# A change to a kernel

A Trainium2 kernel in raw Bass. Each change is traced through the code before it is run; then its result is given, and at the end why.

## The inputs

The reference program's inputs, by name, type and shape:

~~~text
x: float32 [6250, 128]
src: int32 [100000]
dst: int32 [100000]
edge_attr_32: float32 [100000, 32]
edge_weight: float32 [100000]
L0_gnn_W1: float32 [128, 128]
L0_gnn_b1: float32 [128]
L0_gnn_W2: float32 [128, 1]
L0_gnn_b2: float32 [1]
L0_gnn_W4: float32 [128, 128]
L0_gnn_b4: float32 [128]
L1_gnn_W0: float32 [128, 128]
L1_gnn_b0: float32 [128]
L1_gnn_W1: float32 [128, 128]
L1_gnn_b1: float32 [128]
L1_gnn_attention: float32 [2, 4, 32]
L1_gnn_scale: float32 [2, 4, 32]
L1_gnn_offset: float32 [2, 4, 32]
L2_gnn_Wq: float32 [128, 128]
L2_gnn_bq: float32 [128]
L2_gnn_Wk: float32 [128, 128]
L2_gnn_bk: float32 [128]
L2_gnn_Wv: float32 [128, 128]
L2_gnn_bv: float32 [128]
L2_gnn_We: float32 [32, 8]
L2_gnn_be: float32 [8]
L2_gnn_Wo: float32 [128, 128]
L2_gnn_bo: float32 [128]
L2_gnn_ln1_g: float32 [128]
L2_gnn_ln1_b: float32 [128]
L2_gnn_W1: float32 [128, 512]
L2_gnn_b1: float32 [512]
L2_gnn_W2: float32 [512, 128]
L2_gnn_b2: float32 [128]
L2_gnn_ln2_g: float32 [128]
L2_gnn_ln2_b: float32 [128]
L3_gnn_W1: float32 [128, 128]
L3_gnn_a_src1: float32 [4, 32]
L3_gnn_a_dst1: float32 [4, 32]
L3_gnn_b1: float32 [128]
L3_gnn_W2: float32 [128, 128]
L3_gnn_a_src2: float32 [4, 32]
L3_gnn_a_dst2: float32 [4, 32]
L3_gnn_b2: float32 [128]
~~~

## The kernel

This version passes the check below. Parts that the changes do not touch are left out, as marked.

~~~python
import concourse.bass as bass
from concourse import mybir
from contextlib import ExitStack
F32 = mybir.dt.float32
I32 = mybir.dt.int32
BF16 = mybir.dt.bfloat16
ALU = mybir.AluOpType
ACT = mybir.ActivationFunctionType
AX = mybir.AxisListType
N = 6250
E = 100000
D = 128
P = 128
CH = 784
EP = P * CH
B = 14
NG = CH // B
# ... lines 18 to 27 left out
M0 = 20
ZS = 3
ROW = 132
ITEM = 138
TURN = {0: 0, 2: 1, 3: 2, 4: 3}
HEADS = [1, 4, 8, 4, 4]
HD1 = [129, 33, 17, 33, 33]
FW = [h * d for h, d in zip(HEADS, HD1)]
GW = [256, 136, 264, 136, 136]
VO = [128, 0, 128, 0, 0]
SW = [129, 136, 144, 136, 136]
ZW = [ROW, ROW, ROW, 4, 4]
GMAX, SMAX = max(GW), max(SW)
BIAS = ["L0_gnn_b1", "L0_gnn_W2", "L0_gnn_b4", "L1_gnn_b0", "L1_gnn_b1", "att", "scale0", "scale1",
# ... lines 42 to 44 left out
class Steps:
    def __init__(self, sem, start=0):
        self.sem, self.count = sem, start
    def add(self, by=1):
        self.count += by
    def value(self):
        return self.count
def build(nc, a, out):
    with ExitStack() as ctx:
        def sb(name, shape, dt=F32):
            return ctx.enter_context(nc.sbuf_tensor(name, shape, dt))
        def sem(name):
            return ctx.enter_context(nc.semaphore(name))
# ... lines 58 to 71 left out
        rows = sb("rows", [P, 2 * B * GMAX])
        dstf = sb("dstf", [P, 2, B, ROW])
        sums = sb("sums", [P, 2 * B * SMAX])
        msg = sb("msg", [P, B * max(FW)])
# ... lines 76 to 79 left out
        cont = sb("cont", [P, CH])
# ... lines 81 to 85 left out
        bias = sb("bias", [P, len(BIAS), D])
# ... lines 87 to 112 left out
        wt = sb("wt", [P, 2, B])
# ... lines 114 to 117 left out
        fixr = sb("fixr", [P, SMAX])
        fixm = sb("fixm", [P, 4, 8])
        fixk = sb("fixk", [P, 16])
        zrow = sb("zrow", [P, ROW])
# ... lines 122 to 209 left out
        srows = [rows[:, k * (B + 1) * ITEM:(k + 1) * (B + 1) * ITEM].rearrange("p (b k) -> p b k", k=ITEM) for k in range(3)]
        attrT = rows[:, 3 * (B + 1) * ITEM:3 * (B + 1) * ITEM + 512]
        exqs = [rows[:, 6760 + k * 64:6760 + k * 64 + 4 * (B + 1)] for k in range(2)]
        ssums = [sums[:, 0:B * 136], sums[:, B * 136:2 * B * 136], dflat[:, 1792:1792 + B * 136]]
        psA = ctx.enter_context(nc.psum_tensor("psA", [P, 4096], F32))
        psMf = psA[:, 0:2048]
        psM = psMf.rearrange("p (a b) -> p a b", b=512)
# ... lines 217 to 223 stand in the diff
        chain_exq = psA[:, 2048:2048 + 4 * (B + 1)]
        held = psA[:, 2048:2048 + B * D].rearrange("p (b d) -> p b d", d=D)
        heldS = psA[:, 0:B * ROW].rearrange("p (b d) -> p b d", d=ROW)
        seen_at = 2048
        seenf = psA[:, seen_at:seen_at + CH]
        seen = seenf.rearrange("p (w b) -> p w b", b=16)
        earlier = psA[:, seen_at + CH:seen_at + CH + P]
        nodep = psA[:, seen_at + CH + P:seen_at + CH + P + 1]
        lowg = psA[:, seen_at + CH + P + 1:seen_at + CH + P + 1 + 7 * B]
        RANKS = [(0, 10, 3072), (10, B, 3584)]
        cells = psA[:, 3968:3968 + NB]
# ... lines 235 to 241 stand in the diff
        mmH = psMf[:, 0:KB * D].rearrange("p (b d) -> p b d", d=D)
        mmA = psMf[:, KB * D:KB * (D + 8)].rearrange("p (b d) -> p b d", d=8)
# ... lines 244 to 260 left out
        sorted_landed = [sem(f"sorted_landed{k}") for k in range(3)]
        sorted_used = sem("sorted_used")
# ... lines 263 to 268 stand in the diff
        zeroed = sem("zeroed")
        slim_zeroed = sem("slim_zeroed")
# ... lines 271 to 289 left out
        hist_used = sem("hist_used")
# ... lines 291 to 295 left out
        built = sem("built")
        prefix_done = sem("prefix_done")
# ... lines 298 to 304 stand in the diff
        ends1_ready = sem("ends1_ready")
        ends1_T = sem("ends1_T")
# ... lines 307 to 315 left out
        dve_step = sem("dve_step")
        idx_staged = sem("idx_staged")
        rows_landed = [sem(f"rows_landed{s}") for s in range(2)]
        rows_used = sem("rows_used")
        dst_landed = [sem(f"dst_landed{s}") for s in range(2)]
        dst_used = sem("dst_used")
# ... lines 322 to 329 left out
        sums_saved = [sem(f"sums_saved{s}") for s in range(2)]
# ... lines 331 to 374 left out
        zfirst_in = sem("zfirst_in")
        slim_in = sem("slim_in")
        outp = sem("outp")
        def bb(name):
            return BIAS.index(name)
# ... lines 380 to 391 left out
        FIRST_LOADS = 6
        LOADS = len(BIAS) - 2 + 5 + 10 + 4
# ... lines 394 to 400 stand in the diff
                          (dst_used, 2), (attr_turned, 2), (attr_copied, 1), (ebias_done, 1), (ebias_kept, 1),
                          (dhist_used, 2), (built, 2)):
# ... lines 403 to 441 left out
            wide = spread_wide.rearrange("(p c) d -> p c d", c=CH)
            for g in range(NG):
                sp.dma_start(wide[:, g * B:(g + 1) * B, :].rearrange("p b d -> p (b d)"), zeros).then_inc(zeroed, 16)
            sp.wait_ge(zero_tile, 5)
            chunks(ew, "edge_weight", ew_in)
            sp.dma_start(spread_slim.rearrange("(p c) d -> p (c d)", c=CH), sums[:, 0:CH * 4]).then_inc(slim_zeroed, 16)
            sp.dma_start(attr_tail[LASTV:CH, :].rearrange("(p r) d -> p (r d)", p=32), sums[0:32, 0:(CH - LASTV) // 32 * 32]).then_inc(attr_ready, 16)
# ... lines 449 to 468 left out
            def edge_features(g):
                s = g % 2
                sp.wait_ge(attr_turned, g + 1)
                at = bass.ds(g * (B * 32), B * 32)
                for lo, hi in SPLIT:
                    sp.dma_start(attr[lo:hi, s, :], a["edge_attr_32"][lo * CH:hi * CH, :].rearrange("(p c) d -> p (c d)", c=CH)[:, at]).then_inc(attr_landed[s], 16)
                sp.dma_start(attr[P - 1:P, s, :], attr_tail.rearrange("(p c) d -> p (c d)", p=1)[:, at]).then_inc(attr_landed[s], 16)
            for ph in range(6):
                if ph < 5:
                    for g in range(KG if ph else 0):
# ... lines 479 to 482 left out
                        sp.dma_start(dst_table[ph].rearrange("(b p) w -> p b w", p=P)[:, grp(g), :],
                                     zslot(ph, g)[:, 0:KB * ZW[ph]].rearrange("p (b w) -> p b w", b=KB)).then_inc(dtab_saved, 16)
# ... lines 485 to 504 left out
                view = spread[ph].rearrange("(p c) d -> p c d", c=CH)
# ... lines 506 to 509 left out
                if ZW[ph] == 4:
                    sp.dma_start(dflat[:, 0:CH * 4], view.rearrange("p c d -> p (c d)")).then_inc(slim_in, 16)
                if ZW[ph] == ROW:
                    for g in range(NG):
                        sp.wait_ge(dst_used, g + 1 + ph * NG)
                        sp.dma_start(dstf[:, g % 2, :, :].rearrange("p b d -> p (b d)"),
                                     view[:, g * B:(g + 1) * B, :].rearrange("p b d -> p (b d)")).then_inc(dst_landed[g % 2], 16)
# ... lines 517 to 536 left out
        def _(pool):
# ... lines 538 to 549 left out
            pool.memset(sums[:, :], 0.0).then_inc(zeros_ready, 1)
# ... lines 551 to 581 left out
            for ph in range(6):
# ... lines 583 to 587 left out
                ahead = 4 if ph == 3 else 3
# ... lines 589 to 601 left out
                pool.indirect_dma_start(zrow[:, 0:ZW[ph]], None, dst_table[ph][:, :],
                                        bass.IndirectOffsetOnAxis(ap=fixi[:, 0:1], axis=0)).then_inc(zfirst_in, 16)
# ... lines 604 to 616 left out
                else:
                    pool.wait_ge(tab_saved, 16 * KG * (TURN[ph] + 1))
                    for it in range(IT):
                        for s in range(2):
                            g = it * 2 + s
                            pool.wait_ge(idx_staged, g + (1 + TURN[ph] * (NG + 2)))
                            pool.wait_ge(rows_used, g + (1 + TURN[ph] * NG))
                            if g == 1 and ph < 3:
                                spreads_landed()
                            for j in range(B):
                                at = (s * B + j) * GW[ph]
                                pool.indirect_dma_start(rows[:, at:at + GW[ph]], None, table[ph][:, :],
                                                        bass.IndirectOffsetOnAxis(ap=idx[:, s, j:j + 1], axis=0)).then_inc(rows_landed[s], 16)
                    for s in range(2):
                        pool.wait_ge(sums_saved[s], 16 + 16 * IT * (TURN[ph] + 1))
# ... lines 632 to 636 left out
                pool.indirect_dma_start(states[ph][:, :], bass.IndirectOffsetOnAxis(ap=fixi[:, k:k + 1], axis=0),
                                        fixr[:, 0:SW[ph]], None).then_inc(fix_out, 16)
                pool.wait_ge(fix_out, 16 * (ph + 1))
        @block.tensor
        def _(pe):
# ... lines 642 to 655 left out
            pe.matmul(dcells, ident[:, :], zrow[:, 0:NB], start=False, stop=True, skip_group_check=True).then_inc(dhist_done, 1)
# ... lines 657 to 665 left out
            for g in range(M0):
# ... lines 667 to 669 left out
                m.then_inc(hist_used, 1)
# ... lines 671 to 679 left out
                    m = pe.matmul(psX[:, 256 + c:257 + c], W1[:, c * P:(c + 1) * P], lncol[:, 1:2], start=True, stop=True)
                m.then_inc(shift_done, 1)
# ... lines 682 to 687 stand in the diff
            def source_bases():
                pe.wait_ge(base_asked, 1)
# ... lines 690 to 716 left out
            for ph in range(5):
                def turn_x(tile, ready, count):
# ... lines 719 to 721 left out
                    pe.wait_ge(n_xT, xt.value())
# ... lines 723 to 741 left out
                if ph == 3:
                    pe.wait_ge(bias3f_ready, 1)
                    project(0)
                    for k in range(KG):
                        turn_x(x1s[k % 2], x1_ready, k + 1)
                        for i in range(8):
                            if i >= 2:
                                gel.add()
                                pe.wait_ge(n_gelu, gel.value())
# ... lines 751 to 759 left out
                        pe.wait_ge(n_gelu, gel.value())
# ... lines 761 to 767 left out
                for g in range(KG if ph != 3 else 0):
# ... lines 769 to 777 left out
                    if ph:
                        x.add()
                        pe.wait_ge(n_x, x.value())
                    turn(KB, lambda b: t1[:, b, 0:D] if ph else X[:, g * KB + b, :]).then_inc(n_t, 1)
                    xt.add()
                    pe.wait_ge(n_xT, xt.value())
# ... lines 784 to 797 left out
                if ph == 1:
# ... lines 799 to 803 left out
                    for it in range(IT):
                        for s in range(2):
                            g = it * 2 + s
                            pe.wait_ge(attr_landed[s], it * 48 + 48)
# ... lines 808 to 818 left out
                            m.then_inc(ebias_done, 1)
                H, F, d1 = HEADS[ph], FW[ph], HD1[ph]
# ... lines 821 to 826 stand in the diff
                pe.wait_ge(st_diag, ph)
                for k in range(H // 4):
# ... lines 829 to 840 left out
        def _(act):
# ... lines 842 to 854 left out
            def save_first_tables(g):
# ... lines 856 to 858 left out
                act.dma_start(dst_table[0].rearrange("(b p) w -> p b w", p=P)[:, grp(g), :],
                              zslot(0, g)[:, 0:KB * ZW[0]].rearrange("p (b w) -> p b w", b=KB)).then_inc(dtab_saved, 16)
            act.wait_ge(endsT_ready, 1)
            act.activation(endT, psX[0:NB, 128:128 + P], ACT.Copy).then_inc(ends_copied, 1)
            def low_digits():
                act.wait_ge(lowT_done, 1)
                act.activation(lowT[:, 0:4, :].rearrange("r b c -> r (b c)"), psT[0:LB, 0:512], ACT.Copy)
                act.activation(lowT[:, 4:7, :].rearrange("r b c -> r (b c)"), psT[0:LB, 512:7 * P], ACT.Copy).then_inc(lowT_copied, 1)
            def source_ends():
                act.wait_ge(ends1_T, 1)
                act.wait_ge(ends_saved, 16)
                act.activation(endT, psT[0:NB, 0:P], ACT.Copy).then_inc(ends1_copied, 1)
            def payloads():
# ... lines 872 to 874 left out
                for g in range(NG):
                    s, ce = g % 2, slice(g * B, (g + 1) * B)
                    act.wait_ge(dst_used, 2 + NG + g + 1)
# ... lines 878 to 881 left out
                    act.activation(payload[:, s, :, ROW:ROW + 4], heldS[:, :, D:ROW], ACT.Copy).then_inc(held_copied, 1)
                    act.activation(payload[:, s, :, ITEM - 2], ew[:, ce], ACT.Copy)
                    act.activation(payload[:, s, :, ITEM - 1], src[:, ce], ACT.Copy).then_inc(payload_ready, 1)
            def sorted_pass():
# ... lines 886 to 898 left out
                for g in range(NG):
# ... lines 900 to 902 left out
                    act.activation(attrT[0:64, 3 * P:4 * P], psT[0:64, 3 * P:4 * P], ACT.Copy).then_inc(attr_copied, 1)
# ... lines 904 to 912 left out
            for ph in range(6):
                def turned(how=ACT.Copy):
                    t.add()
                    act.wait_ge(n_t, t.value())
# ... lines 917 to 921 left out
                def call(o_ap, i_ap, f, **kw):
                    aq.add()
                    act.wait_ge(n_act, aq.value())
# ... lines 925 to 944 left out
                def evict(g):
# ... lines 946 to 953 left out
                    act.activation(msg[:, 0:KB * D].rearrange("p (b d) -> p b d", d=D), mm256[:, :, 0:D], ACT.Relu).then_inc(n_evict, 1)
# ... lines 955 to 959 left out
                def features(g):
# ... lines 961 to 967 left out
                    if ph == 4:
# ... lines 969 to 972 left out
                        act.activation(aux[:, grp(g), 0:D], mm256[:, :, 0:D], ACT.Copy).then_inc(own_kept, 1)
# ... lines 974 to 981 left out
                    if ph in (1, 2):
                        act.activation(X[:, grp(g), :], t1[:, :, 0:D], ACT.Copy).then_inc(n_kept, 1)
                def keep(g):
                    turned()
                    act.activation(X[:, grp(g), :], yq, ACT.Copy).then_inc(n_kept, 1)
                if ph == 3:
                    turned()
                    inner(0)
                    for k in range(KG):
                        turned()
                        for i in range(8):
# ... lines 993 to 995 left out
                            act.wait_ge(n_ff, ff.value())
                            act.activation(hT[:, i // 2, i % 2 * 448:(i % 2 + 1) * 448], psM[:, 2 + i % 2, 0:448], ACT.Gelu,
                                           scale=1.0, bias=b1c[:, i // 2:i // 2 + 1]).then_inc(n_gelu, 1)
# ... lines 999 to 1023 left out
                if ph == 5:
                    normed(KG - 1)
                    continue
                H, d1, F, W = HEADS[ph], HD1[ph], FW[ph], SW[ph]
                if ph == 1:
                    payloads()
                    sorted_pass()
                else:
# ... lines 1032 to 1037 stand in the diff
                if ph >= 3:
# ... lines 1039 to 1056 stand in the diff
                            act.activation((chain_exq if ph >= 3 else exq)[:, 0:n], df[:, 0:n], ACT.Exp).then_inc(weights_ready, 1)
                            act.wait_ge(sums_saved[s], it * 16 + (16 + 16 * IT * TURN[ph]))
                            mx3, sc3, nf3 = (t[:, 0:n].rearrange("p (h b) -> p h b", h=H) for t in (mx, sc, nf))
                            S3 = sums[:, s * B * W:(s + 1) * B * W].rearrange("p (b w) -> p b w", b=B)
                            m = act.activation(S3[:, :, F:F + H].rearrange("p b h -> p h b"), mx3[:, :, 1:B + 1], ACT.Copy)
                            if g < NG - 1:
                                act.activation(sc3[:, :, 0], mx3[:, :, B], ACT.Copy)
                                m = act.activation(nf3[:, :, 1:B + 1], cont[:, (g + 1) * B:(g + 2) * B].unsqueeze(1).to_broadcast([P, H, B]),
                                                   ACT.Copy, scale=BIG, bias=-BIG)
                            m.then_inc(next_ready, 1)
# ... lines 1067 to 1072 stand in the diff
                                chain_gates(g + 1)
                            act.wait_ge(states_turned, g + 1 + (ph - 3) * NG)
                        if ph:
                            act.wait_ge(next_ready, g + 1 + TURN[ph] * NG - NG)
                        act.dma_start(states[ph][0:EP, :].rearrange("(p c) w -> p c w", c=CH)[:, bass.ds(g * B, B), :].rearrange("p b w -> p (b w)"),
                                      sums[:, s * B * W:(s + 1) * B * W]).then_inc(sums_saved[s], 16)
# ... lines 1079 to 1090 left out
        def _(dve):
            st = Steps(dve_step)
            def link(ins):
                ins.then_inc(dve_step, 1)
                st.add()
                dve.wait_ge(dve_step, st.value())
            def note(ins):
                ins.then_inc(dve_step, 1)
                st.add()
            def tell(ins, steps):
                ins.then_inc(steps.sem, 1)
                steps.add()
                dve.wait_ge(steps.sem, steps.value())
            def tt(o_, a_, b_, op):
                return dve.tensor_tensor(o_, a_, b_, op)
# ... lines 1106 to 1109 left out
            def cp(o_, a_):
                return dve.tensor_scalar(o_, a_, 1.0, None, ALU.mult)
            def stt(o_, a_, s_, b_, op0, op1):
                return dve.scalar_tensor_tensor(o_, a_, s_, b_, op0, op1)
# ... lines 1114 to 1134 left out
            for g in range(NG):
# ... lines 1136 to 1138 left out
                tt(dhotH[s], dhighb[:, ce].unsqueeze(1).to_broadcast([P, NB, B]), numbers[:, 0:NB, :], ALU.is_equal).then_inc(dhist_ready, 1)
# ... lines 1140 to 1183 left out
            def mark_sources(g):
                ce = slice(g * B, (g + 1) * B)
                tt(hotS, lowb[:, ce].unsqueeze(1).to_broadcast([P, P, B]), numbers, ALU.is_equal)
                tt(hotSH, highb[:, ce].unsqueeze(1).to_broadcast([P, NB, B]), numbers[:, 0:NB, :], ALU.is_equal).then_inc(hist_ready, 1)
# ... lines 1188 to 1213 left out
            def source_bases():
                dve.wait_ge(hist_used, NG)
# ... lines 1216 to 1228 left out
            def hold_row(holds, g, j):
                if j:
                    dve.wait_ge(hold_step, holds.value())
                elif g:
                    dve.wait_ge(held_copied, g)
                    dve.wait_ge(dst_landed[g % 2], 16 + 16 * IT + 16 * (g // 2))
# ... lines 1235 to 1238 left out
                if j < B - 1:
                    m.then_inc(hold_step, 1)
                    holds.add()
                else:
                    m.then_inc(dst_used, 1)
            def build(g):
# ... lines 1245 to 1251 left out
                dve.wait_ge(dve_step, st.value())
                link(tt(same[s], lows[s], lowg[:, g % 7 * B:(g % 7 + 1) * B].unsqueeze(2).to_broadcast([P, B, P]), ALU.is_equal))
                tt(same[s], same[s], earlier.unsqueeze(1).to_broadcast([P, B, P]), ALU.mult).then_inc(built, 1)
                dve.wait_ge(built, g + 3)
            def place_edges(holds, g):
# ... lines 1257 to 1273 left out
                dve.wait_ge(dve_step, st.value())
                note(red(spot[:, :], picked))
                if held_next:
                    hold_row(holds, g + 1, 2)
                dve.wait_ge(dve_step, st.value())
                if g >= 2:
                    dve.wait_ge(sort_out[s], 16 * B * (g // 2))
                cp(place[:, s, :], spot[:, :]).then_inc(place_ready, 1)
                if held_next:
                    for j in range(3, B):
                        hold_row(holds, g + 1, j)
                dve.wait_ge(place_ready, g + 1)
            def sort_edges():
                holds = Steps(hold_step, (B - 1) * NG)
                dve.memset(payload[:, :, :, 0:ROW].rearrange("p s b (h d) -> p (s b) h d", d=33)[:, :, :, 32:33], 1.0).then_inc(ones_ready, 1)
                link(dve.memset(seenf, 0.0))
                link(cp(earlier, tmpm))
                dve.tensor_copy(nodep, nodef[:, 0:1]).then_inc(sort_open, 1)
                dve.wait_ge(sort_open, 1)
# ... lines 1293 to 1296 left out
                dve.wait_ge(zfirst_in, 32)
                dve.wait_ge(dst_landed[0], 16 + 16 * IT)
                for j in range(B):
                    hold_row(holds, 0, j)
                dve.wait_ge(dst_used, 2 + NG + 1)
                for g in range(NG):
                    place_edges(holds, g)
                    dve.wait_ge(dst_used, 2 + NG + min(g + 2, NG))
# ... lines 1305 to 1308 left out
            for g in range(M0):
                s, ce = g % 2, slice(g * B, (g + 1) * B)
                if g >= 2:
                    dve.wait_ge(hist_used, g - 1)
                tt(dhotL[s], lowb[:, ce].unsqueeze(1).to_broadcast([P, P, B]), numbers, ALU.is_equal)
                tt(dhotH[s], highb[:, ce].unsqueeze(1).to_broadcast([P, NB, B]), numbers[:, 0:NB, :], ALU.is_equal).then_inc(hist_ready, 1)
            dve.wait_ge(hist_used, M0)
# ... lines 1316 to 1338 left out
            def ask(ins):
# ... lines 1340 to 1342 left out
                dve.wait_ge(n_actd, ad.value())
# ... lines 1344 to 1357 left out
            def take_spread():
                ad.add()
                dve.wait_ge(n_actd, ad.value())
                link(dve.reciprocal(small[:, 10, 0:KB], small[:, 1, 0:KB]))
                stt(small[:, 9, 0:KB], spreadv[:, :, 0], -1.0, small[:, 10, 0:KB], ALU.mult, ALU.mult).then_inc(n_norm, 1)
            def norm(t, tmp, h, o_, last=None):
# ... lines 1364 to 1371 left out
                m = tt(h4(o_, h), h4(t, h), sm(1, h).unsqueeze(3).to_broadcast(full), ALU.mult)
                if last is None:
                    link(m)
                else:
                    tell(m, last)
            def sorted_pass():
                H, d1, F, W = 4, 33, ROW, 136
                n = H * (B + 1)
                e3 = ebuf[:, :].rearrange("p (h c) -> p h c", c=CH)
                fs = Steps(front_step)
                accs = Steps(acc_step, (B - 1) * NG)
                def hb(ap):
                    return ap[:, 0:n].rearrange("p (h b) -> p h b", h=H)
                def front(ins):
                    ins.then_inc(front_step, 1)
                    fs.add()
                def fronted():
                    dve.wait_ge(front_step, fs.value())
# ... lines 1390 to 1410 left out
                def below_max(g):
                    fronted()
                    tt(df[:, 0:n], sc[:, 0:n], mx[:, 0:n], ALU.subtract).then_inc(scores_ready, 1)
# ... lines 1414 to 1418 left out
                def weigh(g):
                    e3x = hb(exqs[g % 2])[:, :, 1:B + 1]
                    dve.wait_ge(weights_ready, NG + g + 1)
                    tt(e3x, e3x, srows[g % 3][:, 1:B + 1, ITEM - 2].unsqueeze(1).to_broadcast([P, H, B]), ALU.mult).then_inc(weighed, 1)
                def messages(g):
                    eq = hb(exqs[g % 2])
                    Sp = ssums[(g - 1) % 3][:, (B - 1) * W:B * W]
# ... lines 1426 to 1428 left out
                    tt(msgp[:, 0:AR * F].rearrange("p (b h d) -> p b h d", b=AR, h=H), h4(srows[g % 3][:, 1:AR + 1, 0:F], H),
                       eq[:, :, 1:AR + 1].rearrange("p h b -> p b h").unsqueeze(3).to_broadcast([P, AR, H, d1]), ALU.mult).then_inc(sorted_used, 1)
# ... lines 1431 to 1434 left out
                def add_row(g, j):
                    S3 = ssums[g % 3].rearrange("p (b w) -> p b w", w=W)
                    if j:
                        dve.wait_ge(acc_step, accs.value())
                    if j == AR:
                        dve.wait_ge(tail_scaled, g + 1)
                    prev = S3[:, j - 1, 0:F] if j else fixr[:, 0:F]
                    m = stt(S3[:, j, 0:F], prev, cg[:, g % 2, j:j + 1], psA[:, msg_at[j]:msg_at[j] + F], ALU.mult, ALU.add)
                    if j < B - 1:
                        m.then_inc(acc_step, 1)
# ... lines 1445 to 1447 left out
                def edge_bias(g):
                    dve.wait_ge(ebias_done, g + 2)
                    tt(e3[:, :, g * B:(g + 1) * B], psX[:, 0:8 * B].rearrange("p (b h) -> p h b", h=8),
                       beb[:, :].unsqueeze(2).to_broadcast([P, 8, B]), ALU.add).then_inc(ebias_kept, 1)
# ... lines 1452 to 1509 left out
            for ph in range(6):
# ... lines 1511 to 1519 left out
                if ph > 0:
                    H, d1, F = HEADS[ph - 1], HD1[ph - 1], FW[ph - 1]
# ... lines 1522 to 1529 left out
                def inner(g):
                    x1 = x1s[g % 2]
                    mm.add()
                    dve.wait_ge(n_mm, mm.value())
                    tell(tt(x1, mmO, X[:, grp(g), :], ALU.add), pr)
                    spread_of(x1)
                def outer_first(g):
                    dve.wait_ge(x1_ready, g + 1)
                    dve.wait_ge(n_kept, kp.value())
# ... lines 1539 to 1558 left out
                def features(g, first=False):
# ... lines 1560 to 1563 left out
                    if ph in (1, 2) and not first or ph in (2, 4) and first:
                        dve.wait_ge(n_kept, kp.value())
# ... lines 1566 to 1613 left out
                def tables(g):
                    Ag = aux[:, grp(g), 0:D]
                    mm.add()
                    dve.wait_ge(n_evict, g + 1) if ph == 1 else dve.wait_ge(n_mm, mm.value())
# ... lines 1618 to 1692 left out
                if ph == 0:
                    first_edges()
                    dve.memset(cont[:, 0:1], 0.0).then_inc(chains_ready, 1)
# ... lines 1696 to 1709 left out
                H, d1, F, W, V = HEADS[ph], HD1[ph], FW[ph], SW[ph], VO[ph]
# ... lines 1711 to 1713 left out
                if ZW[ph] == 4:
                    dve.wait_ge(slim_in, 16 * (ph - 2))
                    dve.wait_ge(zfirst_in, 16 * (ph + 1))
                    z = dflat[:, 0:CH * 4].rearrange("p (c h) -> p c h", h=4)
                    link(cp(z[:, 0, :], zrow[:, 0:4]))
# ... lines 1719 to 1724 stand in the diff
                    link(dve.memset(sums[:, (2 * B - 1) * W:2 * B * W], 0.0))
# ... lines 1726 to 1733 stand in the diff
                ru = Steps(rows_used, 2 + NG * TURN.get(ph, 0))
# ... lines 1735 to 1743 stand in the diff
                    s = g % 2
                    prev = held[:, j - 1, :] if j else held[:, B - 1, :]
                    if j:
                        dve.wait_ge(hold_step, holds.value())
                    if first and j == 0:
                        m = cp(held[:, 0, :], zrow[:, 0:D])
                    else:
                        m = stt(held[:, j, :], prev, same_chain(g)[:, j:j + 1], dstf[:, s, j, 0:D], ALU.mult, ALU.add)
                    if j < B - 1:
                        m.then_inc(hold_step, 1)
                        holds.add()
                    else:
                        m.then_inc(dst_used, 1)
                        du.add()
                def turned_messages(g, G3, Sp):
# ... lines 1759 to 1763 left out
                    note(tt(by_feature[:, :, :, 0], Sp[:, 0:F].rearrange("p (h d) -> p h d", h=H), eq[:, :, 0].unsqueeze(2).to_broadcast([P, H, d1]), ALU.mult))
                    dve.wait_ge(gates_ready, g + 1 + (ph - 3) * NG)
                    tell(tt(by_feature[:, :, :, 1:B + 1].rearrange("p h d b -> p b h d"), h4(G3[:, :, 0:F], H),
# ... lines 1767 to 1772 stand in the diff
                        ahead = not (last and s)
                        G3 = rows[:, s * B * GW[ph]:(s + 1) * B * GW[ph]].rearrange("p (b w) -> p b w", b=B)
                        S3 = sums[:, s * B * W:(s + 1) * B * W].rearrange("p (b w) -> p b w", b=B)
                        Sp = sums[:, ((2 - s) * B - 1) * W:(2 - s) * B * W]
                        ce = bass.ds(g * B, B)
# ... lines 1778 to 1786 stand in the diff
                            link(ts(wt[:, s, :], ex[:, s * B:(s + 1) * B], 1.0, ALU.add))
# ... lines 1788 to 1793 stand in the diff
                                link(tt(G3[:, :, 0:D], G3[:, :, 0:D], held, ALU.mult))
                                link(red(s3.rearrange("p h b -> p b h"), h4(G3[:, :, 0:D], 8)))
                                link(stt(s3, s3, 0.25, e3[:, :, ce], ALU.mult, ALU.add))
                            if ph >= 3:
                                link(tt(s3, G3[:, :, 132:136].rearrange("p b h -> p h b"), e3[:, 0:4, ce], ALU.add))
                                link(stt(s3, s3, 0.2, s3, ALU.mult, ALU.max))
# ... lines 1800 to 1807 left out
                            dve.wait_ge(sums_saved[s], it * 16 + (16 + 16 * IT * TURN[ph]))
                            dve.wait_ge(weights_ready, g + (1 + NG * ph))
                            e3x = hb(exq)[:, :, 1:B + 1]
                            note(tt(fixr[:, 0:F].rearrange("p (h d) -> p h d", h=H), Sp[:, 0:F].rearrange("p (h d) -> p h d", h=H),
                                    hb(exq)[:, :, 0].unsqueeze(2).to_broadcast([P, H, d1]), ALU.mult))
                            tell(tt(msgp[:, 0:B * F].rearrange("p (b h d) -> p b h d", b=B, h=H), h4(G3[:, :, V:V + F], H),
                                    e3x.rearrange("p h b -> p b h").unsqueeze(3).to_broadcast([P, B, H, d1]), ALU.mult), ru)
                            dve.wait_ge(dve_step, st.value())
                        if wide and ahead:
# ... lines 1817 to 1833 stand in the diff
                                accs.add()
                            else:
# ... lines 1836 to 1843 stand in the diff
                            dve.wait_ge(dst_used, du.value())
                wr = Steps(weights_ready)
                if ph != 1:
# ... lines 1847 to 1853 stand in the diff
                            hold(0, j, first=True)
                        dve.wait_ge(dst_used, du.value())
                    for it in range(IT):
                        turn(it, it == IT - 1)
                if ph == 0:
                    dve.wait_ge(first_end, 16)
                    link(tt(chunkf[:, 1:2], firstk[:, 0:1], chunkf[:, 0:1], ALU.min))
                    dve.tensor_scalar(fixi[:, 1:2], chunkf[:, 1:2], -1.0, None, ALU.add).then_inc(fix1_ready, 1)
# ... lines 1862 to 1867 stand in the diff
                    dve.wait_ge(fix_ready, 1)
                    source_bases()
                    continue
# ... lines 1871 to 1882 left out
                dve.tensor_tensor(vv, vv, fixk[:, 0:H].unsqueeze(2).to_broadcast(three), ALU.subtract).then_inc(st_diff, 1)
# ... lines 1884 to 1886 left out
                dve.tensor_tensor(fixm[:, 1, 0:H], fixk[:, 0:H], fixk[:, 8:8 + H], ALU.subtract).then_inc(fix_pair, 1)
# ... lines 1888 to 1894 left out
                dve.tensor_copy(fixr[:, F:F + H], fixk[:, 8:8 + H]).then_inc(fix_ready, 1)
# ... lines 1896 to 1902 left out
def kernel(**inputs):
# ... lines 1904 to 1913 left out
    attention, scale, offset = (_np.asarray(inputs["L1_gnn_" + n]) for n in ("attention", "scale", "offset"))
# ... lines 1915 to 1927 left out
~~~

## The check

Each version is built for the chip and then run in the instruction-level simulator with its race detector on. The run must end, and the outputs must be finite and agree with the reference within bounds. A version can fail by a data race, a semaphore race, a deadlock, NaN or inf, wrong values, a read of memory that it has not written, or a refusal by the build. The simulator fills memory that was never written with NaN and refuses most reads of bytes that still belong to an earlier tile.

## Change 1, to the kernel above

~~~diff
--- before.py
+++ after.py
@@ -217,7 +217,6 @@
         psT = psA[:, 2048:3072]
         psX = psA[:, 3072:4096]
         msgp = psA[:, 0:B * max(FW)]
-        gated = psA[:, 2 * D:(B + 2) * D]
         exq = psA[:, B * max(FW):B * max(FW) + 8 * (B + 1)]
         chain_msg = psA[:, 0:(B + 1) * 132]
         chain_gate = rows[:, 5120:5120 + (B + 1) * 132]
@@ -235,7 +234,10 @@
         dcells = psM[:, 3, 0:NB]
         AR = 11
         msg_at = [j * ROW for j in range(AR)] + [1536 + j * ROW for j in range(B - AR)]
-        w2p = psA[:, 2048 + B * D:2048 + B * D + D]
+        first_held = psA[:, 0:(B + 1) * D]
+        w2p = psA[:, (B + 1) * D:(B + 2) * D]
+        first_acc = psA[:, 2048:2048 + (B + 1) * D]
+        first_gates = [msg[:, 448 + k * 32 * (B + 1):448 + (k + 1) * 32 * (B + 1)].bitcast(BF16) for k in range(2)]
         mm256 = psMf[:, 0:KB * 256].rearrange("p (b d) -> p b d", d=256)
         mmX = psX[:, 0:KB * D].rearrange("p (b d) -> p b d", d=D)
         mmO = psMf[:, 0:KB * D].rearrange("p (b d) -> p b d", d=D)
@@ -263,6 +265,11 @@
         pass_saved = [sem(f"pass_saved{k}") for k in range(3)]
         front_step = sem("front_step")
         gates_ready = sem("gates_ready")
+        turned0 = sem("turned0")
+        carried0 = sem("carried0")
+        held_read0 = sem("held_read0")
+        acc_gates0 = sem("acc_gates0")
+        states_turned0 = sem("states_turned0")
         states_turned = sem("states_turned")
         weighed = sem("weighed")
         tail_scaled = sem("tail_scaled")
@@ -298,7 +305,6 @@
         cell_ready = sem("cell_ready")
         ranks_done = sem("ranks_done")
         gate_ready = sem("gate_ready")
-        msg_ready = sem("msg_ready")
         hold_step = sem("hold_step")
         acc_step = sem("acc_step")
         firstsrc_ready = sem("firstsrc_ready")
@@ -394,7 +400,6 @@
         SPLIT = [(0, 112), (112, P - 1)]
         block = ctx.enter_context(nc.Block())
         XS = [1, 1, 1, 3, 1, 0]
-        MSG_PARTS = [1, 5, 9, 13]
         @block.sync
         def _(sp):
             for q, by in ((rows_used, 2), (sums_saved[0], 16), (sums_saved[1], 16),
@@ -682,6 +687,7 @@
             def count_sources():
                 for g in range(M0, NG):
                     pe.wait_ge(hist_ready, g + 1)
+                    pe.wait_ge(states_turned0, g)
                     for j in range(B):
                         m = pe.matmul(cells, hotS[:, :, j], hotSH[:, :, j], start=False, stop=True, skip_group_check=True)
                     m.then_inc(hist_used, 1)
@@ -821,6 +827,7 @@
                 last = sums[:, (B + B - 1) * SW[ph]:2 * B * SW[ph]]
                 pe.wait_ge(sums_ready, NG * (ph + 1))
                 if ph == 0:
+                    pe.wait_ge(states_turned0, NG)
                     pe.matmul(psX[:, 0:F], chains[0][:, :], last[:, 0:F], start=True, stop=True).then_inc(st_carry, 1)
                     source_bases()
                     continue
@@ -1032,6 +1039,22 @@
                     act.wait_ge(rows_used, 2 + TURN[ph] * NG)
                     for s in range(2):
                         act.activation(idx[:, s, :], src[:, s * B:(s + 1) * B], ACT.Copy).then_inc(idx_staged, 1)
+                def first_gate(k, g):
+                    return act.activation(first_gates[k].rearrange("p (f b) -> p f b", b=B + 1)[:, :, 1:B + 1],
+                                          cont[:, g * B:(g + 1) * B].unsqueeze(1).to_broadcast([P, 64, B]), ACT.Copy)
+                def turn_first(g):
+                    view = first_held.rearrange("p (f b) -> p f b", b=B + 1)
+                    act.wait_ge(held_read0, g + 1)
+                    act.wait_ge(dst_landed[g % 2], 16 + 16 * (g // 2))
+                    if g:
+                        act.activation(view[:, :, 0], view[:, :, B], ACT.Copy).then_inc(carried0, 1)
+                        act.wait_ge(carried0, g)
+                        act.activation(view[:, :, 1:B + 1].rearrange("p f b -> p b f"), dstf[:, g % 2, :, 0:D], ACT.Copy)
+                    else:
+                        act.wait_ge(zfirst_in, 16)
+                        act.activation(view[:, :, 0:2], zrow[:, 0:D].unsqueeze(2).to_broadcast([P, D, 2]), ACT.Copy)
+                        act.activation(view[:, :, 2:B + 1].rearrange("p f b -> p b f"), dstf[:, 0, 1:B, 0:D], ACT.Copy)
+                    first_gate(0, g).then_inc(turned0, 1)
                 def chain_gates(g):
                     act.activation(chain_gate.rearrange("p (f b) -> p f b", b=B + 1)[:, :, 1:B + 1],
                                    cont[:, g * B:(g + 1) * B].unsqueeze(1).to_broadcast([P, F, B]), ACT.Copy).then_inc(gates_ready, 1)
@@ -1039,18 +1062,23 @@
                     act.wait_ge(n_stage, KG * (ph + 1))
                     act.wait_ge(n_kept, 3 * KG)
                     chain_gates(0)
+                acc_rows = first_acc.rearrange("p (f b) -> p f b", b=B + 1)
+                if ph == 0:
+                    turn_first(0)
+                    first_gate(1, 0).then_inc(acc_gates0, 1)
                 for it in range(IT if ph != 1 else 0):
                     for s in range(2):
                         g = it * 2 + s
+                        if ph == 0 and g < NG - 1:
+                            turn_first(g + 1)
                         act.wait_ge(scores_ready, g + (1 + ph * NG))
                         if ph == 0:
                             act.activation(ex[:, s * B:(s + 1) * B], ex[:, s * B:(s + 1) * B], ACT.Exp, scale=-1.0, bias=b2b[:, 0:1]).then_inc(gate_ready, 1)
                             act.wait_ge(weights_ready, g + 1)
+                            act.wait_ge(hist_used, max(g + 1, M0))
                             for j in range(B):
                                 at = (s * B + j) * GW[0] + D
-                                m = act.activation(gated[:, j * D:(j + 1) * D], rows[:, at:at + D], ACT.Copy, scale=wt[:, s, j:j + 1])
-                                if j in MSG_PARTS[:-1]:
-                                    m.then_inc(msg_ready, 1)
+                                m = act.activation(acc_rows[:, :, j + 1], rows[:, at:at + D], ACT.Copy, scale=wt[:, s, j:j + 1])
                             m.then_inc(rows_used, 1)
                         else:
                             n = H * (B + 1)
@@ -1067,6 +1095,16 @@
                         act.wait_ge(rows_used, g + (3 + TURN[ph] * NG))
                         act.activation(idx[:, s, :], src[:, bass.ds((g + 2) * B, B)], ACT.Copy).then_inc(idx_staged, 1)
                         act.wait_ge(sums_ready, g + (1 + ph * NG))
+                        if ph == 0:
+                            act.wait_ge(sums_saved[s], it * 16 + 16)
+                            m = act.activation(sums[:, s * B * W:(s + 1) * B * W].rearrange("p (b w) -> p b w", b=B)[:, :, 0:D],
+                                               acc_rows[:, :, 1:B + 1].rearrange("p f b -> p b f"), ACT.Copy)
+                            if g < NG - 1:
+                                m = act.activation(acc_rows[:, :, 0], acc_rows[:, :, B], ACT.Copy)
+                            m.then_inc(states_turned0, 1)
+                            if g < NG - 1:
+                                first_gate(1, g + 1).then_inc(acc_gates0, 1)
+                            act.wait_ge(states_turned0, g + 1)
                         if ph >= 3:
                             act.activation(S3[:, :, 0:F], chain_msg.rearrange("p (f b) -> p b f", b=B + 1)[:, 1:B + 1, :], ACT.Copy).then_inc(states_turned, 1)
                             if g < NG - 1:
@@ -1719,6 +1757,7 @@
                     for h in range(4):
                         link(dve.tensor_tensor_scan(ebuf[:, h * CH:(h + 1) * CH], cont[:, :], z[:, :, h], 0.0, ALU.mult, ALU.add))
                 e3 = ebuf[:, :].rearrange("p (h c) -> p h c", c=CH)
+                hrd = Steps(held_read0)
                 if ph != 1:
                     for s in range(2):
                         dve.wait_ge(sums_saved[s], 16 + 16 * IT * TURN[ph])
@@ -1726,8 +1765,12 @@
                     if ph >= 3:
                         dve.wait_ge(n_kept, kp.value())
                         link(dve.memset(chain_gate.rearrange("p (f b) -> p f b", b=B + 1)[:, :, 0], 0.0))
-                    link(dve.memset(held[:, B - 1, :], 0.0)) if ZW[ph] == ROW else None
-                    link(cp(w2p, bias[:, bb("L0_gnn_W2"), :])) if ph == 0 else None
+                    link(dve.memset(held[:, B - 1, :], 0.0)) if ph == 2 else None
+                    if ph == 0:
+                        for gate in first_gates:
+                            link(dve.memset(gate.rearrange("p (f b) -> p f b", b=B + 1)[:, :, 0], 0.0))
+                        link(dve.memset(first_acc.rearrange("p (f b) -> p f b", b=B + 1)[:, :, 0], 0.0))
+                        tell(cp(w2p, bias[:, bb("L0_gnn_W2"), :]), hrd)
                     link(dve.memset(mx[:, :], 0.0))
                 du = Steps(dst_used, 2 + NG * ph)
                 su = Steps(sums_ready, NG * ph)
@@ -1735,9 +1778,8 @@
                 sr = Steps(scores_ready, NG * ph)
                 holds = Steps(hold_step, (B - 1) * NG * ph)
                 accs = Steps(acc_step, (B - 1) * NG * ph)
-                parts = Steps(msg_ready)
                 wide = int(ZW[ph] == ROW)
-                part, A = (msgp, F) if ph else (gated, D)
+                part, A = msgp, F
                 def same_chain(g):
                     return cont[:, g * B:(g + 1) * B]
                 def hold(g, j, first=False):
@@ -1767,6 +1809,15 @@
                             eq[:, :, 1:B + 1].rearrange("p h b -> p b h").unsqueeze(3).to_broadcast([P, B, H, d1]), ALU.mult), ru)
                     dve.wait_ge(dve_step, st.value())
                     tell(dve.tensor_tensor_scan(chain_msg, chain_gate, chain_msg, 0.0, ALU.mult, ALU.add), su)
+                def halves_of(tile):
+                    n = 64 * (B + 1)
+                    return tile[:, 0:n], tile[:, n:2 * n]
+                def hold_first(g):
+                    dve.wait_ge(turned0, g + 1)
+                    for k in range(2):
+                        m = dve.tensor_tensor_scan(halves_of(first_held)[k], first_gates[0], halves_of(first_held)[k], 0.0, ALU.mult, ALU.add)
+                    m.then_inc(dst_used, 1)
+                    du.add()
                 def turn(it, last):
                     for s in range(2):
                         g = it * 2 + s
@@ -1778,9 +1829,11 @@
                         dve.wait_ge(rows_landed[s], it * (16 * B) + (16 * B + TURN[ph] * IT * 16 * B))
                         if ph == 0:
                             G1 = G3[:, :, 0:D]
-                            link(tt(G1, held, G1, ALU.subtract))
-                            link(stt(G1, G1, 0.0, w2p.unsqueeze(1).to_broadcast([P, B, D]), ALU.max, ALU.mult))
+                            dve.wait_ge(dst_used, du.value())
+                            link(tt(G1, first_held.rearrange("p (f b) -> p b f", b=B + 1)[:, 1:B + 1, :], G1, ALU.subtract))
+                            tell(stt(G1, G1, 0.0, w2p.unsqueeze(1).to_broadcast([P, B, D]), ALU.max, ALU.mult), hrd)
                             if g >= M0:
+                                dve.wait_ge(hist_used, g)
                                 mark_sources(g)
                             tell(red(ex[:, s * B:(s + 1) * B], G1), sr)
                             dve.wait_ge(gate_ready, g + 1)
@@ -1788,6 +1841,15 @@
                             tell(dve.reciprocal(wt[:, s, :], wt[:, s, :]), wr)
                             dve.wait_ge(sums_saved[s], it * 16 + 16)
                             note(dve.tensor_tensor_scan(S3[:, :, D], same_chain(g), wt[:, s, :], Sp[:, D:D + 1], ALU.mult, ALU.add))
+                            if ahead:
+                                hold_first(g + 1)
+                            dve.wait_ge(rows_used, g + 3)
+                            dve.wait_ge(acc_gates0, g + 1)
+                            for k in range(2):
+                                m = dve.tensor_tensor_scan(halves_of(first_acc)[k], first_gates[1], halves_of(first_acc)[k], 0.0, ALU.mult, ALU.add)
+                            tell(m, su)
+                            dve.wait_ge(dve_step, st.value())
+                            continue
                         else:
                             s3 = hb(sc)[:, :, 1:B + 1]
                             if ph == 2:
@@ -1817,17 +1879,11 @@
                             nxt = (it + s) * 16 + (16 + 16 * IT * ph)
                             dve.wait_ge(dst_landed[1 - s], nxt)
                         for j in range(B):
-                            if ph == 0 and j in [0] + [k + 1 for k in MSG_PARTS[:-1]]:
-                                if j <= MSG_PARTS[-2]:
-                                    parts.add()
-                                    dve.wait_ge(msg_ready, parts.value())
-                                else:
-                                    dve.wait_ge(rows_used, g + 3)
                             if j:
                                 dve.wait_ge(acc_step, accs.value())
                                 prev = S3[:, j - 1, 0:A]
                             else:
-                                prev = fixr[:, 0:A] if ph else Sp[:, 0:A]
+                                prev = fixr[:, 0:A]
                             m = stt(S3[:, j, 0:A], prev, same_chain(g)[:, j:j + 1], part[:, j * A:(j + 1) * A], ALU.mult, ALU.add)
                             if j < B - 1:
                                 m.then_inc(acc_step, 1)
@@ -1836,8 +1892,6 @@
                                 m.then_inc(sums_ready, 1)
                                 su.add()
                             if wide and ahead:
-                                if ph == 0 and j == 0:
-                                    dve.wait_ge(hist_used, g + 1)
                                 hold(g + 1, j)
                         dve.wait_ge(sums_ready, su.value())
                         if wide and ahead:
@@ -1847,7 +1901,9 @@
                     if ph:
                         link(cp(hb(sc)[:, :, 0], hb(mx)[:, :, B]))
                         link(ts(hb(nf)[:, :, 1:B + 1], same_chain(0).unsqueeze(1).to_broadcast([P, H, B]), -1.0, ALU.add, BIG, ALU.mult))
-                    if wide:
+                    if ph == 0:
+                        hold_first(0)
+                    if ph == 2:
                         dve.wait_ge(dst_landed[0], 16 + 16 * IT * ph)
                         dve.wait_ge(zfirst_in, 16 * (ph + 1))
                         for j in range(B):
@@ -1862,6 +1918,7 @@
                     dve.wait_ge(fix1_ready, 1)
                 last = sums[:, (2 * B - 1) * W:2 * B * W]
                 if ph == 0:
+                    dve.wait_ge(states_turned0, NG)
                     dve.wait_ge(st_carry, 1)
                     dve.wait_ge(fix_in, 16)
                     dve.tensor_tensor(fixr[:, 0:F], fixr[:, 0:F], psX[:, 0:F], ALU.add).then_inc(fix_ready, 1)
~~~

### Trace

1. Inventory, in diff order.
   - `gated` (PSUM 256:2048) goes.
   - `first_held` = psA[0:1920] (banks 0-3), `w2p` = psA[1920:2048] (bank 3), `first_acc` = psA[2048:3968] (banks 4-7). `first_gates` are two BF16 views of `msg`, words 448:928 and 928:1408.
   - New semaphores: turned0, carried0, held_read0, acc_gates0, states_turned0. `msg_ready` and `MSG_PARTS` go.
   - PE: `count_sources` waits states_turned0 >= g, and the ph 0 end waits for NG.
   - ACT: `first_gate` and `turn_first`; weighted rows go to `acc_rows`; a copy from PSUM into `sums`, a carry, and gates for the next group.
   - DVE setup: gate and accumulator column 0 cleared, w2p told to held_read0, `held` memset only for ph 2.
   - DVE: `parts` and the ph 0 choice of `part` go; `hold_first` is added; the ph 0 branch ends in scans and `continue`. The per-row loop loses its ph 0 cases, including the hist_used wait before `hold`.
   - DVE: ph 0 starts with `hold_first(0)`, ph 2 keeps `hold(0, j, first=True)`, and the fix-up waits states_turned0 >= NG.

2. Sizes. (B+1)*D = 15*128 = 1920, and 2048+1920 = 3968, where `cells` starts, so there is no overlap. Each scan half is 64*15 = 960 elements. A gate has 32*15 = 480 words, or 960 BF16 values, which matches. `msg` has 14*136 = 1904 words, above 1408. Where hotS lies is left out. Sizes close.

3. Operands. Each scan takes its gates from SBUF and its data from PSUM, and writes PSUM in fp32. The subtract has one PSUM input (`first_held`) and one SBUF input (G1), and the `stt` has only w2p from PSUM. The Trainium skill allows a VectorE instruction one PSUM tensor input, so these are legal.

4. Can ACT overwrite `first_held` while DVE reads it? held_read0 is 1 after w2p, then g+2 after the stt of turn g. `turn_first(0)` waits for 1 and `turn_first(g+1)` waits for g+2. At g=0 it waits for 2, after turn 0 has read its rows through `link`; at g=54 it waits for 56. The reverse direction is `dve.wait_ge(turned0, g + 1)`, and the subtract waits on dst_used: 3 at g=0, 58 at g=55. Inside ACT, column B is read into column 0 and carried0 is waited to g before the overwrite. Closed.

5. First values. At g=0, columns 0 and 1 both hold zrow. The gate of column 0 is 0, and cont[0] was set to 0 by `dve.memset(cont[:, 0:1], 0.0)`. The scan gives zrow in column 1, as the old `cp` did. Column 0 of both gates and of first_acc is cleared before hrd is told. ACT writes the remaining gate columns before turned0 or acc_gates0. No unwritten read is found here.

6. dstf. The load of group g waits dst_used >= g+1. With 2 at the start, group 2 needs 3, which is `hold_first(0)`, and that comes after ACT read slot 0. ACT waits dst_landed >= 16+16*(g//2). Closed.

7. Bank 7: PE cells against first_acc. At g<20 ACT waits hist_used >= 20. At g=20 PE waits states_turned0 >= 20, so turn 19 is turned out and its carry is done. ACT then waits hist_used >= 21 before writing acc_rows. The DVE scan waits `rows_used, g + 3`, after those ACT writes. At g=55 PE needs 55 and ACT needs 56. No cycle appears: hist_ready of g comes before scores_ready of g on DVE, and needs of ACT nothing later than turn g-1, which issues turn_first(g). `dve.wait_ge(hist_used, g)` protects hotS. Closed.

8. Sums. ACT writes columns 0:D after sums_saved reaches it*16+16; DVE writes column D after the same wait. The store follows sums_ready g+1 and states_turned0 g+1. The next acc gates are written after the sums_ready wait, and the next scan waits acc_gates0 g+2. The last PE carry waits for 56, and the DVE fix-up reads psX after st_carry. Closed.

9. Which running semaphores did ph 0 feed through removed paths? The old ph 0 turn went through the per-row loop. `if j < B - 1: m.then_inc(acc_step, 1)` gave 13 increments per group, 13*56 = 728 in all. `hold(g, j)` with `m.then_inc(hold_step, 1)` also gave 13 per group: group 0 from the initial loop and 55 groups ahead, 728 in all. The new ph 0 branch ends in `continue`, and `hold_first` increments only dst_used. The phase now adds 0 to acc_step and 0 to hold_step.

10. Do later users still count from 728? `sort_edges` is unchanged: `holds = Steps(hold_step, (B - 1) * NG)`, so its Python count starts at 728. At g=0, j=0 `hold_row` takes neither wait branch, increments the semaphore to 1 and makes the count 729. At j=1, `dve.wait_ge(hold_step, holds.value())` asks for 729 while the semaphore stands at 1. The remaining increments come from DVE itself, behind this wait.

11. Could a seed make up the difference? The start list on SP is fully printed across the hunk and its next lines: rows_used, the two sums_saved, dst_used, attr_turned, attr_copied, ebias_done, ebias_kept, dhist_used, built. Neither hold_step nor acc_step is in it, and the diff adds no other increment. The old start of 728 equals exactly what ph 0 used to supply, so an unseen seed would have disagreed with the passing count. The suspicion stands.

12. Later places have the same fault. `sorted_pass` has `accs = Steps(acc_step, (B - 1) * NG)` and would ask for 729 at j=1. Phase 2 has `holds = Steps(hold_step, (B - 1) * NG * ph)`, starting at 1456. dst_used is still right: ph 0 ends at 2+56 = 58, as `sort_edges` expects.

13. Weighing. The ph 0 pipeline closes on data, banks and counts as printed. The first certain fault is the hold_step wait in `sort_edges`, for 729 against 1, on every schedule; the acc_step wait lies behind it. With DVE stopped there, payloads and the sort cannot advance, so the forecast is a hang after phase 0. Left-out lines on the placement of hotS are a smaller uncertainty.

Verdict before the run: it deadlocks (chance of passing: 3 in 100).

### Result

The version deadlocked.

~~~text
DeadlockException: Deadlock detected!
simulate(): machine quiescent with 60 timeline(s) still parked — deadlock:
  core 0 I-17167: parked on SemWait { wait: SyncWait { sync_type: semaphore, id: 164, ant_name: Some("cell_ready"), wait_mode: sem_ge_imm, wait_value: Some(1), wait_reg: None }, receive_overhead_ns: 29 }
  core 0 I-24235: parked on SemWait { wait: SyncWait { sync_type: semaphore, id: 189, ant_name: Some("dst_used"), wait_mode: sem_ge_imm, wait_value: Some(59), wait_reg: None }, receive_overhead_ns: 8 }
[cut]
~~~

## Trying a fix

Steps 9 to 12 found this. The message's `dst_used` wait for 59 needs row B-1 of `hold_row` at g=0, behind the `hold_step` wait for 729 against 1. Every later start, including both in phase 2, must drop by 728, phase 0's lost share.

~~~diff
--- before.py
+++ after.py
@@ -1323,5 +1323,5 @@
                 dve.wait_ge(place_ready, g + 1)
             def sort_edges():
-                holds = Steps(hold_step, (B - 1) * NG)
+                holds = Steps(hold_step)
                 dve.memset(payload[:, :, :, 0:ROW].rearrange("p s b (h d) -> p (s b) h d", d=33)[:, :, :, 32:33], 1.0).then_inc(ones_ready, 1)
                 link(dve.memset(seenf, 0.0))
@@ -1418,5 +1418,5 @@
                 e3 = ebuf[:, :].rearrange("p (h c) -> p h c", c=CH)
                 fs = Steps(front_step)
-                accs = Steps(acc_step, (B - 1) * NG)
+                accs = Steps(acc_step)
                 def hb(ap):
                     return ap[:, 0:n].rearrange("p (h b) -> p h b", h=H)
@@ -1777,6 +1777,6 @@
                 ru = Steps(rows_used, 2 + NG * TURN.get(ph, 0))
                 sr = Steps(scores_ready, NG * ph)
-                holds = Steps(hold_step, (B - 1) * NG * ph)
-                accs = Steps(acc_step, (B - 1) * NG * ph)
+                holds = Steps(hold_step, (B - 1) * NG * max(ph - 1, 0))
+                accs = Steps(acc_step, (B - 1) * NG * max(ph - 1, 0))
                 wide = int(ZW[ph] == ROW)
                 part, A = msgp, F
~~~

In phase 1, both counts now start at 0, so row 1 asks for 1. That phase adds 13*56 = 728, which is the new start of phase 2. Phase 0 uses neither count. `dst_used` already ends phase 0 at 58. The patch adds no space and no increment. The remaining risk is a race or a wrong value after phase 0 that the hang hid, for instance where left-out lines reuse PSUM or `msg`. Passing is likely. Chance of passing: 85 in 100.

The patched version passed the check.

The pass confirms that the four new starts together let the run finish with right values; no hunk was tested alone, and the patched version was not run on a chip. The patch cures the fault: each wait asks again for increments already issued before it. It adds no wait and gives up neither an overlap nor a part of the change. The count of 728 for `acc_step` in phase 1 rests partly on the left-out loop around `add_row`.

## Why change 1 failed

The rule is the code's own arithmetic: a wait for at least a count passes only if instructions that can issue before it supply that count. The Trainium skill's page on debugging hangs names unsatisfiable semaphore waits as a usual cause, so a chip would hang too; it was not run there. Before the change, the row-by-row loop and `hold` of phase 0 supplied the increments that the later starts assumed.

The trace in hindsight. The verdict before the run was right. Steps 9 to 11 decided it: the increments lost from two semaphores, no seed in the start list, and a first wait that nothing could meet. Step 12's later places, `accs` in `sorted_pass` and the phase 2 start of `holds`, were real starts to move, and the patched version moves both; it also moves the phase 2 start of `accs`, which step 12 did not name. The pass of the patched version, in the simulator only, supports the bank, gate and `sums` closings of steps 2 to 8, since it leaves those lines alone. Step 2 left the place of hotS open on left-out lines. Step 10 leans on `hold_row`, whose middle lines are left out, though its wait and increment are printed. The printed part of the message shows waits on `cell_ready` and `dst_used`, not the `hold_step` wait itself; that link comes from the code and from the pass of the patched version.

To carry over. When a change removes instructions that increment a semaphore, list each such semaphore and find every later wait or hard-coded start, such as `Steps(hold_step, (B - 1) * NG)`, that counted on those increments. Then either lower those counts or supply the lost increments in another ordered way.
